# A change to a kernel

A Trainium2 kernel in raw Bass. Each change is traced through the code before it is run; then its result is given, and at the end why.

## The inputs

From the reference program:

~~~python
kernel_name = 'mk_vit_tower_cls_d2_tok_img768_r4_384d76'
~~~

The reference program's inputs, by name, type and shape:

~~~text
x: float32 [4, 3, 512, 192]
cls_tok: float32 [1, 1, 192]
L0_tok_freq_bands: float32 [6]
L0_tok_W: float32 [192, 6912]
L0_attn_norm1_w: float32 [192]
L0_attn_w_in: float32 [192, 780]
L0_attn_conv_w: float32 [384, 4]
L0_attn_w_bc: float32 [384, 96]
L0_attn_D_skip: float32 [6]
L0_attn_w_out: float32 [384, 192]
L0_attn_norm2_w: float32 [192]
L0_attn_ff_w1: float32 [192, 768]
L0_attn_ff_b1: float32 [768]
L0_attn_ff_w2: float32 [768, 192]
L0_attn_ff_b2: float32 [192]
L0_ffn_ln1_g: float32 [192]
L0_ffn_ln1_b: float32 [192]
L0_ffn_in_proj_w: float32 [576, 192]
L0_ffn_in_proj_b: float32 [576]
L0_ffn_out_proj_w: float32 [192, 192]
L0_ffn_out_proj_b: float32 [192]
L0_ffn_ln2_g: float32 [192]
L0_ffn_ln2_b: float32 [192]
L0_ffn_router_w: float32 [8, 192]
L0_ffn_router_b: float32 [8]
L0_ffn_w1: float32 [8, 192, 768]
L0_ffn_b1: float32 [8, 768]
L0_ffn_w2: float32 [8, 768, 192]
L0_ffn_b2: float32 [8, 192]
L1_attn_W: float32 [4, 192, 192]
L1_attn_b: float32 [4, 192]
L1_attn_bn_gamma: float32 [4, 192]
L1_attn_bn_beta: float32 [4, 192]
L1_attn_bn_mean: float32 [4, 192]
L1_attn_bn_var: float32 [4, 192]
L1_ffn_gumbel_weights: float32 [3]
L1_ffn_n1l_g: float32 [192]
L1_ffn_n1l_b: float32 [192]
L1_ffn_n1s_g: float32 [192]
L1_ffn_n1s_b: float32 [192]
L1_ffn_w_qkv: float32 [192, 576]
L1_ffn_w_proj: float32 [192, 192]
L1_ffn_b_proj: float32 [192]
L1_ffn_n2l_g: float32 [192]
L1_ffn_n2l_b: float32 [192]
L1_ffn_n2s_g: float32 [192]
L1_ffn_n2s_b: float32 [192]
L1_ffn_w_fc1: float32 [192, 768]
L1_ffn_b_fc1: float32 [768]
L1_ffn_w_fc2: float32 [768, 192]
L1_ffn_b_fc2: float32 [192]
~~~

## The kernel

This version passes the check below. Parts that the changes do not touch are left out, as marked.

~~~python
from contextlib import ExitStack
import numpy as np
import concourse.bass as bass
from concourse import mybir
ALU = mybir.AluOpType
ACT = mybir.ActivationFunctionType
F32 = mybir.dt.float32
F16 = mybir.dt.float16
I32 = mybir.dt.int32
X = mybir.AxisListType.X
BATCH, SEQ, D = 4, 512, 192
T = SEQ + 1
NT = BATCH * T
TT = 114
NTILE = NT // TT
CW = 3 * TT
NCH = NT // CW
DH = D // 2
NW = SEQ * 3 * D * BATCH // (BATCH * SEQ)
NB2 = 12
HEADS, HD = 12, 16
FF = 4 * D
NF = FF // 128
EXPERTS = 8
DIN, SH, ST, SP = 384, 6, 8, 64
L = 57
NC1 = T // L
NBC = NT // L
LANES = NBC * SH // 2
KT = [(k * TT, min(TT, T - k * TT)) for k in range((T + TT - 1) // TT)]
W_SCALE = 64.0
MAGIC = 12582912.0
TWO_PI = 6.283185
HALF_PI = 1.5707963
CONST = {}
def _constants():
# ... lines 37 to 43 stand in the diff
    parts.append(("swap", swap))
    parts.append(("h48", (p // 8)[:, None] == np.arange(SH)[None]))
    for z in range(2):
        parts.append((f"sel{z}", ((p % SH)[:, None] == (q // 16)[None]) & (((q // 8) % 2) == z)[None]))
    parts.append(("bc", (p // SH)[:, None] == np.arange(NBC // 2)[None]))
    parts.append(("kv", (p // HD)[:, None] == (q // HD)[None]))
    parts.append(("rank", np.broadcast_to(EXPERTS - np.arange(EXPERTS), (128, EXPERTS))))
    at, cols = 0, []
    for name, a in parts:
        CONST[name] = (at, a.shape[1])
        at += a.shape[1]
        cols.append(np.asarray(a, np.float32))
    return np.ascontiguousarray(np.concatenate(cols, 1))
CONSTANTS = _constants()
class Own:
    def __init__(self, eng, sem):
        self.eng, self.sem, self.n = eng, sem, 0
    def did(self, ins):
        self.n += 1
        ins.then_inc(self.sem, 1)
        return ins
    def wait(self, but=0):
        if self.n > but:
            self.eng.wait_ge(self.sem, self.n - but)
class Core:
    def __init__(self, nc, ins):
        self.nc, self.ins, self.sems = nc, ins, []
        self.stored = nc.alloc_semaphore("out_stored")
        self.pair = [nc.alloc_psum_tensor(f"banks{2 * i}{2 * i + 1}", [128, 1024], F32) for i in range(4)]
        self.bank = [self.pair[i // 2][:, i % 2 * 512:(i % 2 + 1) * 512] for i in range(8)]
    def sem(self, name):
        self.sems.append(self.nc.alloc_semaphore(name))
        return self.sems[-1]
    def layer_end(self):
        self.nc.all_engine_barrier()
        self.nc.clear_and_free_semaphores(self.sems)
        self.nc.all_engine_barrier()
        self.sems = []
    def sb(self, ctx, name, shape, dt=F32):
        return ctx.enter_context(self.nc.sbuf_tensor(name, shape, dt))
    def const(self, name, rows=128):
        at, n = CONST[name]
        return self.consts[0:rows, at:at + n]
def bc(ap, shape):
    return ap.broadcast_to(shape)
def load_shared(c, out_ctx):
    nc = c.nc
    c.consts = c.sb(out_ctx, "consts", [128, CONSTANTS.shape[1]])
    c.ones = c.sb(out_ctx, "ones", [128, 512])
    c.hN = c.sb(out_ctx, "hN", [128, NTILE, D])
    loaded, ones_set = c.sem("consts_loaded"), c.sem("ones_set")
    with nc.Block() as block:
        @block.sync
        def _(sp):
            sp.dma_start(c.consts[:, :], c.ins["consts"]).then_inc(loaded, 16)
            sp.wait_ge(loaded, 16)
        @block.vector
        def _(dve):
            dve.memset(c.ones[:, :], 1.0).then_inc(ones_set, 1)
            dve.wait_ge(ones_set, 1)
def layer_buffers(c, ctx):
    c.xN = c.sb(ctx, "xN", [128, NTILE, D])
    c.xT = c.sb(ctx, "xT", [128, 2, NT])
    ones_row = c.sem("ones_row")
    with c.nc.Block() as block:
        @block.vector
        def _(dve):
            dve.memset(c.xT[DH:DH + 1, :, :], 1.0).then_inc(ones_row, 1)
def tok_features(c):
    nc = c.nc
    NCC = 5
    REST = NW % 128
    CC = [(k * 128, min(128, NW - k * 128)) for k in range(NCC)]
    HALF = NT // 2
    with ExitStack() as ctx:
        wT = c.sb(ctx, "tok_wT", [128, 2, NCC, NB2, D], F16)
        rT = c.sb(ctx, "raw_T", [128, NCC, NT])
        freq = c.sb(ctx, "freq", [128, 9])
        with ExitStack() as early:
            w = c.sb(early, "tok_w", [DH, 2, NW * NB2])
# ... lines 124 to 128 left out
            for i in range(BATCH):
                for k, (c0, n) in enumerate(CC):
                    jobs.append(("raw", i, k, n))
            for k, (c0, n) in enumerate(CC):
                for f in range(0, NB2, 2):
                    jobs.append(("w", k, f, n))
# ... lines 135 to 139 left out
            with nc.Block() as block:
                @block.sync
                def _(sp):
                    for b in range(BATCH):
# ... lines 144 to 155 left out
                def _(pe):
                    pe.wait_ge(raw_in, 16 * BATCH)
                    idn = c.const("ident")
                    for n, (kind, a, k, m) in enumerate(jobs):
# ... lines 160 to 170 left out
                        else:
                            if n == BATCH * NCC:
                                pe.wait_ge(w_in, 32)
                            c0 = CC[a][0]
                            for f in range(2):
                                for o in range(2):
                                    s = c0 * NB2 + k + f
                                    src = w[:, o, s:s + (m - 1) * NB2 + 1:NB2]
                                    idw = c.const("ident", DH)[:, 0:DH]
# ... lines 180 to 188 left out
                def _(dve):
                    for b in range(BATCH):
# ... lines 191 to 205 left out
                def _(act):
                    for n, (kind, b, k, m) in enumerate(jobs):
# ... lines 208 to 210 left out
                        act.copy(rT[:, k, b * T + 1:(b + 1) * T], c.bank[n % 8][:, :]).then_inc(ev[1], 1)
# ... lines 212 to 222 left out
        steps = [(hf, k, f, wf) for hf in range(2)
                 for k, f, wf in [(k, f, f) for k in range(NCC - 1) for f in range(6)]
                 + [(NCC - 1, 6 + p, 2 * p) for p in range(3)]]
        per = len(steps) // 2
        with nc.Block() as block:
# ... lines 228 to 233 left out
            def _(dve):
# ... lines 235 to 241 left out
                for n, (hf, k, f, wf) in enumerate(steps):
# ... lines 243 to 258 left out
                low_part(dve, len(steps) - 1, 1)
                write_h(1)
            @block.scalar
            def _(act):
                def high_parts(n):
# ... lines 264 to 267 left out
                    act.copy(fh[:, s, :, 0, :], feat[:, s, :, :]).then_inc(fhigh, 1)
                for n in range(len(steps)):
# ... lines 270 to 279 left out
            def _(pool):
                for n in range(len(steps)):
                    low_part(pool, n, 0)
            @block.tensor
            def _(pe):
                for n, (hf, k, f, wf) in enumerate(steps):
# ... lines 286 to 289 left out
                    for z, y in ((0, 0), (0, 1), (1, 0)):
                        for q in range(2):
                            if z:
                                pe.wait_ge(flow[q], n + 1)
                            for t in range(9):
                                ins = pe.matmul(c.bank[t // 2][0:TT, (t % 2) * D:(t % 2 + 1) * D],
                                                fh[:, s, q, z, t * TT:(t + 1) * TT], wT[:, y, k, 6 * q + wf, :],
                                                start=(n % per == 0 and q == z == y == 0 and t % 2 == 0),
                                                stop=(n % per == per - 1 and q == z == 1), skip_group_check=True)
# ... lines 299 to 303 left out
            def _(sp):
                sp.wait_ge(out_v, 18)
                for b in range(BATCH):
                    t, r = divmod(b * T, TT)
                    sp.dma_start(c.hN[r:r + 1, t, :], c.ins["cls_tok"][0]).then_inc(cls_in, 16)
                sp.wait_ge(cls_in, 16 * BATCH)
# ... lines 310 to 323 left out
def norm(c, name, outer, kind, gains, biases=None, residual=False, split=None):
    nc = c.nc
    with ExitStack() as ctx:
# ... lines 327 to 333 left out
        own_s, gb_in = c.sem(name + "_v_own"), c.sem(name + "_gains_in")
# ... lines 335 to 340 left out
        both = bool(outer and kind)
# ... lines 342 to 351 left out
        with nc.Block() as block:
# ... lines 353 to 362 left out
            def copy_out(eng, par):
                if n_dma:
                    eng.wait_ge(gb_in, 16 * n_dma)
                for n in range(2 * NCH):
# ... lines 367 to 390 left out
                    if split and par == 1:
                        eng.wait_ge(ev[0], ch + 1)
                        eng.wait_ge(ev[1], ch + 1)
                        cols = slice(ch * CW, (ch + 1) * CW)
                        eng.copy(split.h[:, 0:2, cols], split.x[:, :, cols]).then_inc(high, 1)
            def low_part(eng, ch, o):
                eng.wait_ge(high, ch + 1)
                cols, r = slice(ch * CW, (ch + 1) * CW), (128, 64)[o]
# ... lines 399 to 406 left out
            def _(dve):
                own = Own(dve, own_s)
# ... lines 409 to 474 left out
            def _(pe):
                for n in range(2 * NCH):
# ... lines 477 to 480 left out
                    for i in range(3):
                        for p0, c0, k in spans[o]:
                            ps = c.bank[n % 8][p0:p0 + k, i * TT:(i + 1) * TT]
                            y, idn = src[0:TT, 3 * ch + i, c0:c0 + k], c.const("ident", TT)[:, 0:TT]
                            ins = pe.matmul(ps, y, idn, start=True, stop=True) if p0 else pe.transpose(ps, y, idn)
                    ins.then_inc(tp, 1)
def mixer(c):
    with ExitStack() as ctx:
# ... lines 489 to 499 left out
        acT = c.sb(ctx, "C_start_T", [96, NT])
        place = [c.xT[:, o, :].bitcast(F16) for o in range(2)]
        half = Halves()
        half.b = place[0][0:112, 0:NT]
        half.ch = place[0][0:112, NT:2 * NT]
        half.cl = place[1][0:48, 0:NT]
        half.spare = place[1][0:48, NT:2 * NT]
        half.wh = c.sb(ctx, "B_end_high", [128, NBC * 96], F16)
        half.wl = c.sb(ctx, "B_end_low", [L, NBC * 96], F16)
        with ExitStack() as inner:
            mixer_bc(c, inner, raw, gs, ab, zx, acT, half)
        with ExitStack() as inner:
            mixer_chain(c, inner, sg, vT, gs, acT, half, de)
# ... lines 513 to 516 left out
def to_tokens(c, name, loads, terms, row, into=None, spike=None):
# ... lines 518 to 554 left out
def mixer_project(c, sg, vT, coef):
    nc = c.nc
    PROJ = 2 * DIN + 2 * SH
    S3 = T // 3
    with ExitStack() as ctx:
        vpad = c.sb(ctx, "v_padded", [128, 3, BATCH, T + 3])
# ... lines 561 to 567 left out
        pad0, own_s, conv = c.sem("v_pad_zeroed"), c.sem("mixp_v_own"), c.sem("convolved")
        pdone, pcopy, a1, a2 = c.sem("params_done"), c.sem("params_copied"), c.sem("params_act"), c.sem("params_max")
        qs, qt, silu = c.sem("lane_ready"), c.sem("lane_transposed"), c.sem("u_done")
        jobs = [(g, m, b, s) for m in range(3) for b in range(BATCH) for s in range(3) for g in (1, 0)]
        with nc.Block() as block:
# ... lines 573 to 578 left out
            def _(pe):
                pe.wait_ge(w_in, 16)
                for i in range(NBC):
                    for o in range(2):
                        ins = pe.matmul(c.bank[7][0:L, i * 2 * SH:(i + 1) * 2 * SH],
                                        c.xT[0:DH, o, i * L:(i + 1) * L], w[:, o, 2 * DIN:PROJ],
                                        start=(o == 0), stop=(o == 1))
                ins.then_inc(pdone, 1)
                for n, (g, m, b, s) in enumerate(jobs):
                    if n >= 6:
                        pe.wait_ge(ev[n % 2], (n - 6) // 2 + 1)
                    for o in range(2):
                        ins = pe.matmul(c.bank[n % 6][:, 0:S3], w[:, o, g * DIN + m * 128:g * DIN + (m + 1) * 128],
# ... lines 592 to 594 left out
                    if n == len(jobs) // 2:
                        pe.wait_ge(qs, 1)
                        for q in range(3):
                            for g2 in range(2):
                                at = (q * 2 + g2) * L
                                ins = pe.transpose(c.bank[6][0:LANES, at:at + L],
                                                   q3[0:L, q, g2 * LANES:(g2 + 1) * LANES],
                                                   c.const("ident", L)[:, 0:L])
                        ins.then_inc(qt, 1)
            @block.scalar
            def _(act):
# ... lines 606 to 610 left out
                def silu_u(i):
                    m, b = divmod(i, BATCH)
# ... lines 613 to 624 left out
            def _(dve):
                own = Own(dve, own_s)
# ... lines 627 to 633 left out
                def convolve(m, b):
                    o = vT[:, m, b * T:(b + 1) * T]
                    dve.wait_ge(ev[0], 3 * (m * BATCH + b + 1))
# ... lines 637 to 675 left out
def mixer_responses(c, ctx, coef, gs, ab, zx, de, vT, raw):
# ... lines 677 to 684 left out
    own_s, masked = c.sem("scan_steps"), c.sem("lane_masked_ready")
# ... lines 686 to 692 left out
    per = [min(5, NBC - 5 * i) for i in range(8)]
    def bc_range(i):
        return slice(i * 480, i * 480 + per[i] * 96)
    def bc_after(n):
        return n // 3 if n % 3 == 2 and n // 3 < 8 else None
    with nc.Block() as block:
# ... lines 699 to 702 left out
        def _(dve):
            own = Own(dve, own_s)
# ... lines 705 to 733 left out
            for q in range(2):
                vals = [zb[0:P, q, 0:1], g[0:P, q, L - 1, 1:2], g[0:P, q, L - 1, 0:1], zb[0:P, q, 1:2]]
                for j, v in enumerate(vals):
                    dve.tensor_scalar(r[0:P, q, j, :], c.const("bc", P), v, None, ALU.mult).then_inc(masked, 1)
# ... lines 738 to 744 left out
        def _(act):
            for n, (q, t0) in enumerate(jobs):
                k = min(4, L - t0)
                act.wait_ge(tp, n + 1)
                act.copy(gs[0:L, t0:t0 + k, q * P:(q + 1) * P],
                         c.bank[n % 6][0:L, 0:k * P].rearrange("p (a b) -> p a b", a=k)).then_inc(ev, 1)
                i = bc_after(n)
                if i is not None:
                    act.wait_ge(done, i + 1)
                    act.copy(raw[0:L, bc_range(i)], c.bank[6 + i % 2][0:L, 0:per[i] * 96]).then_inc(moved, 1)
        @block.tensor
        def _(pe):
            idn = c.const("ident", P)[:, 0:P]
            for n, (q, t0) in enumerate(jobs):
# ... lines 759 to 761 left out
                pe.wait_ge(own_s, scan_count(t0 + k - 1))
# ... lines 763 to 788 left out
            for j in range(2):
                for q in range(2):
                    at = 256 + j * NBC + q * (NBC // 2)
                    for z in range(2):
                        ins = pe.matmul(c.bank[7][0:96, at:at + NBC // 2], c.const(f"sel{z}", P), r[0:P, q, 2 * j + z, :],
# ... lines 794 to 797 left out
def mixer_bc(c, ctx, raw, gs, ab, zx, acT, half):
# ... lines 799 to 807 left out
    own_s = c.sem("bc_own")
    sm, rt, nd = c.sem("bc_sums"), c.sem("bc_roots"), c.sem("bc_normed_ready")
    names = ("zeroed", "transposed", "high", "low", "start_copied", "end_ready", "end_high", "end_low")
    zeroed, tp, high, low, acd, bwd, bwh, bwl = (c.sem("bc_" + q) for q in names)
    per = [min(5, NBC - 5 * i) for i in range(8)]
    jobs = [(kind, i) for kind in (2, 0, 1) for i in range(0, NBC, 8)]
    with nc.Block() as block:
        @block.tensor
        def _(pe):
            for n, (kind, i) in enumerate(jobs):
# ... lines 818 to 826 left out
                for j in range(i, i + k):
                    src = (bcn[0:L, kind, j * SH:(j + 1) * SH, :].rearrange("p a b -> p (a b)") if kind < 2 else
                           ac[0:L, j * SH:(j + 1) * SH, :, :].rearrange("p a b c -> p (a b c)"))
                    ins = pe.transpose(c.bank[n % 8][0:rows, (j - i) * L:(j - i + 1) * L], src,
                                       c.const("ident", L)[:, 0:L])
                ins.then_inc(tp, 1)
        def job(n):
            kind, i = jobs[n]
            k = min(8, NBC - i)
            return kind, slice(i * L, (i + k) * L), c.bank[n % 8][:, 0:k * L]
        @block.gpsimd
        def _(pool):
            pool.memset(half.b[32:64, :], 0.0).then_inc(zeroed, 1)
            pool.memset(half.ch[32:64, :], 0.0).then_inc(zeroed, 1)
            pool.memset(half.wh[32:64, :], 0.0).then_inc(zeroed, 1)
            pool.wait_ge(bwh, 2)
            pool.tensor_tensor(half.wl[:, :], bwf, half.wh[0:L, :], ALU.subtract).then_inc(bwl, 1)
        @block.scalar
        def _(act):
            act.activation(bcn[0:L].rearrange("p a b c -> p (a b c)"), raw[:, :], ACT.Square).then_inc(squares, 1)
            act.wait_ge(sm, 1)
            act.activation(sr[0:L, :], ss[0:L, :], ACT.Sqrt).then_inc(rt, 1)
            act.wait_ge(zeroed, 3)
            for n in range(len(jobs)):
                kind, cols, ps = job(n)
                if n == len(jobs) - 1:
                    act.wait_ge(bwd, 2)
                    act.copy(half.wh[0:L, :], bwf).then_inc(bwh, 1)
                    act.copy(half.wh[64:64 + L, :], bwf).then_inc(bwh, 1)
                act.wait_ge(tp, n + 1)
                if kind == 0:
                    act.copy(half.b[0:48, cols], ps[0:48]).then_inc(high, 1)
                elif kind == 1:
                    act.copy(half.ch[0:48, cols], ps[0:48]).then_inc(high, 1)
                    act.copy(half.ch[64:112, cols], ps[0:48]).then_inc(high, 1)
                else:
                    act.copy(acT[:, cols], ps[0:96]).then_inc(acd, 1)
        @block.vector
        def _(dve):
            own = Own(dve, own_s)
            dve.wait_ge(squares, 1)
            own.did(dve.tensor_reduce(ss[0:L, :], bcn[0:L].rearrange("p a b c -> p (a b) c"), X, ALU.add))
            own.wait()
            dve.tensor_scalar(ss[0:L, :], ss[0:L, :], 1e-12, None, ALU.add).then_inc(sm, 1)
            dve.wait_ge(rt, 1)
            own.did(dve.reciprocal(ss[0:L, :], sr[0:L, :]))
            own.wait()
            for i in range(8):
                k = per[i] * SH
                dve.tensor_tensor(bcn[0:L, :, i * 30:i * 30 + k, :].rearrange("p z g n -> p g z n"),
                                  raw[0:L, i * 480:i * 480 + k * 2 * ST].rearrange("p (g z n) -> p g z n", z=2, n=ST),
                                  ss[0:L, i * 60:i * 60 + 2 * k].rearrange("p (g z) -> p g z", z=2).unsqueeze(3)
                                  .broadcast_to((L, k, 2, ST)), ALU.mult).then_inc(nd, 1)
            dve.wait_ge(nd, 8)
            for z in range(2):
                dve.tensor_tensor(ac[:, :, z, :], bcn[0:L, 1, :, :],
                                  ab[0:L, z, :].unsqueeze(2).broadcast_to((L, NG, ST)), ALU.mult).then_inc(nd, 1)
            def low_part(n):
                kind, cols, ps = job(n)
                dve.wait_ge(high, n - 4 if kind == 0 else 5 + 2 * (n - 9))
                if kind == 0:
                    dst, hi = half.b[64:112, cols], half.b[0:48, cols]
                else:
                    dst, hi = half.cl[:, cols], half.ch[0:48, cols]
                dve.tensor_tensor(dst, ps[0:48], hi, ALU.subtract).then_inc(low, 1)
            for n in range(5, 10):
                low_part(n)
            dve.wait_ge(nd, 10)
            dve.wait_ge(tp, 5)
            for z in range(2):
                end = zx[0:L, :] if z == 0 else gs[0:L, L - 1, :]
                dve.tensor_tensor(bw[:, :, z, :], bcn[0:L, 0, :, :],
                                  end.unsqueeze(2).broadcast_to((L, NG, ST)), ALU.mult).then_inc(bwd, 1)
            for n in range(10, len(jobs)):
                low_part(n)
def mixer_chain(c, ctx, sg, vT, gs, acT, half, de):
    nc = c.nc
    LOW = 64
    cbh = c.sb(ctx, "C_by_head_high", [112, 2, SH, L], F16)
    cbl = half.spare[:, 0:2 * SH * L].rearrange("p (s h t) -> p s h t", s=2, h=SH)
    mask = c.sb(ctx, "head_mask", [112, SH], F16)
    u = c.sb(ctx, "u_halves", [128, 2, DIN], F16)
    wt = c.sb(ctx, "mix_matrix", [L, 2, SH, L])
    wh = c.sb(ctx, "mix_matrix_high", [128, 2, SH, L], F16)
# ... lines 911 to 924 stand in the diff
    with nc.Block() as block:
        @block.sync
        def _(sp):
            for e in range(2):
                for k in range(3):
                    h = 2 * k + e
                    sp.dma_start(dsk[64 * e:64 * e + 64, k:k + 1], c.ins["L0_attn_D_skip"][h:h + 1].rearrange(
                        "(a n) -> a n", a=1).broadcast_to((64, 1))).then_inc(d_in, 16)
        @block.gpsimd
        def _(pool):
            pool.memset(u[32:64, :, :], 0.0).then_inc(init, 1)
            pool.memset(wh[32:64, :, :, :], 0.0).then_inc(init, 1)
            pool.memset(mask[32:64, :], 0.0).then_inc(init, 1)
            pool.wait_ge(init, 3)
            pool.tensor_copy(mask[0:48, :], c.const("h48", 48)).then_inc(init, 1)
            pool.wait_ge(init, 4)
            pool.tensor_copy(mask[64:112, :], c.const("h48", 48)).then_inc(init, 1)
            pool.wait_ge(init, 5)
            for n, (ch, b, bc_) in enumerate(steps):
                cols = slice(bc_ * L, (bc_ + 1) * L)
                if n >= 2:
                    pool.wait_ge(cb_done, n - 1)
                pool.tensor_tensor(cbh[:, n % 2, :, :], half.ch[:, cols].unsqueeze(1).broadcast_to((112, SH, L)),
                                   mask[:, :].unsqueeze(2).broadcast_to((112, SH, L)), ALU.mult).then_inc(cbd_ready, 1)
                if n:
                    pool.wait_ge(cbd_ready, 2 * n)
                pool.wait_ge(cbd_ready, 2 * n + 1)
                pool.tensor_tensor(cbl[:, n % 2, :, :], half.cl[:, cols].unsqueeze(1).broadcast_to((48, SH, L)),
                                   mask[0:48, :].unsqueeze(2).broadcast_to((48, SH, L)), ALU.mult
                                   ).then_inc(cbd_ready, 1)
                pool.wait_ge(cbd_ready, 2 * n + 2)
                if n < last:
                    if n >= 2:
                        pool.wait_ge(s_done, n - 1)
                    for z, m in ((0, c.const("ident", 96)[:, 0:96]), (1, c.const("swap", 96))):
                        pool.tensor_tensor(tq[:, z, :], m, de[:, z, bc_:bc_ + 1].broadcast_to((96, 96)),
                                           ALU.mult).then_inc(tm_parts, 1)
                    pool.wait_ge(tm_parts, 2 * n + 2)
                    pool.tensor_tensor(tm[:, n % 2, :], tq[:, 0, :], tq[:, 1, :], ALU.add
                                       ).then_inc(tm_ready, 1)
                    pool.wait_ge(tm_ready, n + 1)
# ... lines 966 to 977 stand in the diff
        @block.tensor
        def _(pe):
            def prepare(n):
                ch, b, bc_ = steps[n]
                cols = slice(bc_ * L, (bc_ + 1) * L)
                if n >= 2:
                    pe.wait_ge(u_low, n - 1)
                for k in range(3):
                    ins = pe.transpose(c.bank[n % 2][0:L, k * 128:(k + 1) * 128], vT[:, k, cols], c.const("ident"))
                ins.then_inc(u_t, 1)
                pe.wait_ge(cbd_ready, 2 * n + 2)
                if n >= 2:
                    pe.wait_ge(wt_ready, n - 1)
                ps = c.bank[2 + n % 2][0:L, 0:SH * L]
                pe.matmul(ps, half.b[:, cols], cbh[:, n % 2, :, :].rearrange("p a b -> p (a b)"),
                          start=True, stop=False)
                pe.matmul(ps, half.b[0:48, cols], cbl[:, n % 2, :, :].rearrange("p a b -> p (a b)"),
                          start=False, stop=True).then_inc(cb_done, 1)
            prepare(0)
            for n, (ch, b, bc_) in enumerate(steps):
                if n + 1 < N:
                    prepare(n + 1)
                ybank, sbank = c.bank[4 + n % 2], c.bank[6 + n % 2]
                if n >= 2:
                    pe.wait_ge(y_used, 3 * (n - 1))
                if ch:
# ... lines 1004 to 1023 stand in the diff
                        us = u[:, n % 2, h * SP:(h + 1) * SP]
                        pe.matmul(ps, us[0:LOW + L], wh[0:LOW + L, n % 2, h, :],
                                  start=(ch == 0), stop=False, skip_group_check=True)
                        ins = pe.matmul(ps, us[0:L], wl[:, n % 2, h, :], start=False, stop=True,
                                        skip_group_check=True)
                ins.then_inc(y_done, 1)
        @block.vector
        def _(dve):
            own = Own(dve, own_s)
            def prepare(n):
                ch, b, bc_ = steps[n]
                dve.wait_ge(u_high, n + 1)
                if n >= 2:
                    dve.wait_ge(y_done, n - 1)
                dve.tensor_tensor(u[LOW:LOW + L, n % 2, :], c.bank[n % 2][0:L, 0:DIN], u[0:L, n % 2, :], ALU.subtract
                                  ).then_inc(u_low, 1)
                dve.wait_ge(cb_done, n + 1)
                if n >= 2:
                    dve.wait_ge(wt_high, 2 * (n - 1))
                dve.tensor_tensor(wt[:, n % 2, :, :],
                                  c.bank[2 + n % 2][0:L, 0:SH * L].rearrange("p (a b) -> p a b", a=SH),
                                  gs[0:L, :, bc_ * SH:(bc_ + 1) * SH].rearrange("p t h -> p h t"),
                                  ALU.mult).then_inc(wt_ready, 1)
            def low_part(n):
# ... lines 1048 to 1053 stand in the diff
            for n, (ch, b, bc_) in enumerate(steps):
                if n + 1 < N:
                    prepare(n + 1)
                if n < last:
# ... lines 1058 to 1064 stand in the diff
                dve.wait_ge(y_done, n + 1)
                for k in range(3):
                    dve.scalar_tensor_tensor(yd[:, n % 2, k, :], vT[:, k, bc_ * L:(bc_ + 1) * L], dsk[:, k:k + 1],
                                             c.bank[4 + n % 2][:, k * L:(k + 1) * L], ALU.mult, ALU.add
                                             ).then_inc(y_used, 1)
                dve.wait_ge(y_used, 3 * (n + 1))
                o = sg[:, :, bc_ * L:(bc_ + 1) * L]
                own.did(dve.tensor_tensor(o, yd[:, n % 2, :, :], o, ALU.mult))
def mlps(c, name, x, variants, func):
    nc = c.nc
    with ExitStack() as ctx:
        w1f = c.sb(ctx, name + "_w1_in", [128, 2, FF])
        w2f = c.sb(ctx, name + "_w2_in", [128, NF, D])
        w1 = c.sb(ctx, name + "_w1", [128, 2, 3, FF], F16)
        w2 = c.sb(ctx, name + "_w2", [128, 2, NF, 2, D], F16)
        b1 = c.sb(ctx, name + "_b1", [128, 2, NF])
        b2 = c.sb(ctx, name + "_b2", [128, 2, D])
        hid = c.sb(ctx, name + "_hidden", [128, 2, NF, CW])
        hh = c.sb(ctx, name + "_hidden_halves", [128, 2, 2, NF, CW], F16)
        part = c.sb(ctx, name + "_sum", [128, 2, D])
        w1_in, w2_in = c.sem(name + "_w1_loaded"), c.sem(name + "_w2_loaded")
        b_in = [c.sem(name + "_b_in0"), c.sem(name + "_b_in1")]
        w_high, w_scaled, w_split = c.sem(name + "_w_high"), c.sem(name + "_w_scaled"), c.sem(name + "_w_split")
        up, act_done, high, low, down, own_s, added = (
            c.sem(name + q) for q in ("_up", "_act", "_high", "_low", "_down", "_part_own", "_added"))
        sets = [va for k, va in enumerate(variants) if k == 0 or va["w1"] is not variants[k - 1]["w1"]]
        jobs = [(va, next(u for u, su in enumerate(sets) if su["w1"] is va["w1"]), ch)
                for va in variants for ch in va["chunks"]]
        first, final = {}, {}
        for n, (va, u, ch) in enumerate(jobs):
            first.setdefault(u, n)
            final[u] = n
        F2 = NF // 2
        with nc.Block() as block:
            @block.sync
            def _(sp):
                for v, va in enumerate(sets):
                    s = v % 2
                    if v:
                        sp.wait_ge(w_split, 3 * v)
                    w = va["w1"]
                    sp.dma_start(w1f[:, 0, :], w[0:128, :]).then_inc(w1_in, 16)
                    for p in (0, 64):
                        sp.dma_start(w1f[p:p + 64, 1, :], w[128:D, :]).then_inc(w1_in, 16)
                    sp.dma_start(w2f[:, :, :], va["w2"].rearrange("(f p) n -> p f n", p=128)).then_inc(w2_in, 16)
                    if v >= 2:
                        sp.wait_ge(act_done, NF * (final[v - 2] + 1))
                        sp.wait_ge(added, 3 * (final[v - 2] + 1))
                    sp.dma_start(b1[:, s, :], va["b1"].rearrange("(f p) -> p f", p=128),
                                 allow_slow_non_contiguous=True).then_inc(b_in[s], 16)
                    sp.dma_start(b2[:, s, :], va["b2"].rearrange("(a n) -> a n", a=1).broadcast_to((128, D))
                                 ).then_inc(b_in[s], 16)
            def split_weights(v, hi_eng, scale, lo_eng):
                s = v % 2
                highs = [(w1[:, s, 0:2, :], w1f[:, :, :], w1_in, 48), (w2[:, s, :, 0, :], w2f[:, :, :], w2_in, 16)]
                lows = [(w1[:, s, 2, :], w1f[:, 0, :], w1[:, s, 0, :], 1),
                        (w1[64:128, s, 1, :], w1f[64:128, 1, :], w1[64:128, s, 1, :], 1),
                        (w2[:, s, :, 1, :], w2f[:, :, :], w2[:, s, :, 0, :], 2)]
                if hi_eng is not None:
                    if v >= 2:
                        hi_eng.wait_ge(down, 3 * (final[v - 2] + 1))
                    for dst, src, loaded, per in highs:
                        hi_eng.wait_ge(loaded, per * (v + 1))
                        scale(dst, src).then_inc(w_high, 1)
                if lo_eng is not None:
                    if hi_eng is not None:
                        for src, need in ((w1f, 1), (w2f, 2)):
                            lo_eng.wait_ge(w_high, 2 * v + need)
                            lo_eng.tensor_scalar(src[:, :, :], src[:, :, :], W_SCALE, None, ALU.mult
                                                 ).then_inc(w_scaled, 1)
                    for k, (dst, a, b, need) in enumerate(lows):
                        lo_eng.wait_ge(w_high, 2 * v + need)
                        if hi_eng is not None:
                            lo_eng.wait_ge(w_scaled, 2 * (v - 1) + need)
                        if k:
                            lo_eng.wait_ge(w_split, 3 * v + k)
                        if hi_eng is not None:
                            ins = lo_eng.tensor_tensor(dst, a, b, ALU.subtract)
                        else:
                            ins = lo_eng.scalar_tensor_tensor(dst, a, W_SCALE, b, ALU.mult, ALU.subtract)
# ... lines 1145 to 1150 left out
            def _(pe):
# ... lines 1152 to 1166 left out
                for n, (va, v, ch) in enumerate(jobs):
# ... lines 1168 to 1171 left out
                    for i in range(3):
# ... lines 1173 to 1176 left out
                        t = slice(i * TT, (i + 1) * TT)
                        for f in range(NF):
                            def high_products():
                                return pe.matmul(ps, hh[:, n % 2, 0, f, t], w2[:, s, f, :, 0:cols],
                                                 start=(f == 0), stop=(f == NF - 1), skip_group_check=True)
                            if f == 0:
                                high_products()
                            pe.matmul(ps[:, 0, :], hh[:, n % 2, 1, f, t], w2[:, s, f, 0, 0:cols],
                                      start=False, stop=False, skip_group_check=True)
# ... lines 1186 to 1189 left out
            def _(act):
                split_weights(0, act, lambda dst, src: act.activation(dst, src, ACT.Copy, scale=W_SCALE), None)
                for n, (va, v, ch) in enumerate(jobs):
# ... lines 1193 to 1197 left out
                    for f in range(NF):
# ... lines 1199 to 1202 left out
                        if f % 2:
                            act.wait_ge(act_done, m + 1)
                            act.copy(hh[:, n % 2, 0, f - 1:f + 1, :], hid[:, n % 2, f - 1:f + 1, :]).then_inc(high, 1)
            @block.vector
            def _(dve):
                own = Own(dve, own_s)
# ... lines 1209 to 1240 left out
def qkv(c, name, source, bias, q2, kT, v):
    nc = c.nc
    E2 = 64
    with ExitStack() as ctx:
        w = c.sb(ctx, name + "_w", [DH + 1, 2, 3 * D])
        wrow = c.sb(ctx, name + "_rows", [DH, 6, D]) if bias is not None else None
        parts = c.sb(ctx, name + "_parts", [128, 2, 2, HEADS, E2], F16)
# ... lines 1248 to 1252 left out
        tiles = [(b, k) for b in range(BATCH) for k in range(len(KT))]
# ... lines 1254 to 1259 left out
        with nc.Block() as block:
# ... lines 1261 to 1268 left out
            def _(pool):
                pool.memset(parts[:, :, 0, :, :], 0.0).then_inc(init, 1)
                pool.memset(parts[:, :, 1, :, :], 0.0).then_inc(init, 1)
                pool.tensor_copy(idh[:, :], c.const("ident")).then_inc(init, 1)
                pool.memset(v[:, :, :, :, HD:2 * HD], 1.0).then_inc(init, 1)
                pool.wait_ge(init, 4)
                pool.memset(parts[:, :, 1, :, 32:33], -1.0).then_inc(init, 1)
                for n in range(N):
                    m = cols(n)[1]
                    pool.wait_ge(high, n + 1)
                    for z, at in ((0, 33), (1, 16)):
                        pool.tensor_copy(parts[0:m, n % 2, z, :, at:at + HD], parts[0:m, n % 2, z, :, 0:HD]
                                         ).then_inc(again, 1)
            @block.tensor
            def _(pe):
                if bias is not None:
                    pe.wait_ge(w_in, 16)
                    for a in range(6):
                        for o in range(2):
                            ins = pe.transpose(c.bank[a][0:DH, o * DH:(o + 1) * DH],
                                               wrow[:, a, o * DH:(o + 1) * DH], c.const("ident", DH)[:, 0:DH])
# ... lines 1290 to 1312 left out
                for n in range(N):
# ... lines 1314 to 1321 left out
                    for z in range(2):
                        for g in range(HEADS // 2):
                            ins = pe.transpose(turned_bank(n, z)[:, g * TT:g * TT + m],
                                               parts[0:m, n % 2, z, 2 * g:2 * g + 2, :].rearrange("p h e -> p (h e)"),
# ... lines 1326 to 1331 left out
            def _(act):
                act.wait_ge(init, 5)
                for n in range(N + 1):
                    if n < N:
# ... lines 1336 to 1340 left out
                        act.copy(parts[0:m, n % 2, :, :, 0:HD],
# ... lines 1342 to 1344 left out
                        act.copy(v[0:m, b, k, :, 0:HD], c.bank[2 + n % 2][0:m, 0:D].rearrange("p (h e) -> p h e", e=HD)
                                 ).then_inc(v_out, 1)
                    if n:
                        at, m = cols(n - 1)
                        act.wait_ge(turned, 2 * n - 1)
                        for e in range(2):
                            act.copy(q2[64 * e:64 * e + 64, :, e, at:at + m], turned_view(n - 1, 0, 64 * e, 64 * e + 64)
                                     ).then_inc(q_out, 1)
            @block.vector
            def _(dve):
# ... lines 1355 to 1362 left out
                for n in range(N + 1):
                    if n < N:
# ... lines 1365 to 1367 left out
                        for z, to in ((0, 16), (1, 33)):
                            dve.tensor_tensor(parts[0:m, n % 2, z, :, to:to + HD], ps[:, z, :, :],
                                              parts[0:m, n % 2, z, :, 0:HD], ALU.subtract).then_inc(low, 1)
# ... lines 1371 to 1377 left out
def attention(c, name, q2, kT, v, aT):
# ... lines 1379 to 1383 left out
    groups = [(b, j) for b in range(BATCH) for j in range(3)]
    G = len(groups)
    with ExitStack() as ctx:
# ... lines 1387 to 1413 left out
        def copy_max(eng, copy, g, gi):
# ... lines 1415 to 1417 left out
            for e in range(2):
                r = 64 * e + 32
                copy(q2[r:r + 1, 2 * j + gi, e, b * T:(b + 1) * T], bank[r:r + 1, 0:T]).then_inc(mc[gi], 1)
        with nc.Block() as block:
            @block.gpsimd
            def _(pool):
                pool.tensor_copy(idh[:, :], c.const("ident")).then_inc(init, 1)
# ... lines 1425 to 1521 left out
            def _(act):
                def copy_sums(n):
# ... lines 1524 to 1528 left out
                    act.copy(aT[:, j, at:at + HALF], acc[:, 0:HALF]).then_inc(copied, 1)
                copy_max(act, act.copy, 0, 0)
                turned_in = {turn_of(("m", g, 0)): g for g in range(1, G)}
                for n in range(G * NB):
# ... lines 1533 to 1541 left out
                    if n in turned_in:
                        copy_max(act, act.copy, turned_in[n], 0)
# ... lines 1544 to 1553 left out
def attention_layer(c, name, w_qkv, b_qkv, project):
    with ExitStack() as ctx:
        aT = c.sb(ctx, name + "_aT", [128, 3, NT])
        with ExitStack() as inner:
            q2 = c.sb(inner, name + "_q2", [128, HEADS // 2, 2, NT], F16)
            kT = c.sb(inner, name + "_kT", [128, HEADS // 2, NT], F16)
            v = c.sb(inner, name + "_v", [128, BATCH, len(KT), HEADS, 2 * HD])
# ... lines 1561 to 1563 left out
def heads_out(c, name, aT, weights):
    nc = c.nc
    with ExitStack() as ctx:
# ... lines 1567 to 1571 left out
        with nc.Block() as block:
# ... lines 1573 to 1576 left out
            def _(pe):
                for n in range(NTILE + 2):
                    if n < NTILE:
                        if n >= 3:
                            pe.wait_ge(divided, n - 2)
                        for j in range(3):
                            ins = pe.transpose(c.bank[n % 3][0:TT, j * 128:(j + 1) * 128],
                                               aT[:, j, n * TT:(n + 1) * TT], c.const("ident"))
                        ins.then_inc(tokens, 1)
                    i = n - 1
                    if 0 <= i < NTILE:
# ... lines 1588 to 1590 left out
                        for k in range(2):
                            ins = pe.transpose(c.bank[3 + i % 2][0:DH, k * TT:(k + 1) * TT],
                                               o[0:TT, i % 2, k * DH:(k + 1) * DH], c.const("ident", TT)[:, 0:TT])
# ... lines 1594 to 1607 left out
            def _(act):
                for i in range(NTILE):
# ... lines 1610 to 1612 left out
                    act.copy(oT[0:DH, i % 2, :, :], c.bank[3 + i % 2][0:DH, 0:2 * TT].rearrange("p (k t) -> p k t", k=2)
# ... lines 1614 to 1634 left out
def out_proj0(c, ctx, aT):
    nc = c.nc
    row = c.sb(ctx, "outp_rows", [DH, 2, D])
    w = c.sb(ctx, "outp_w", [DH + 1, 2, D])
    w_in, b_in, tp, placed = (c.sem("outp_w" + x) for x in ("_in", "_bias_in", "_turned", "_placed"))
    with nc.Block() as block:
# ... lines 1641 to 1653 left out
        def _(pe):
            pe.wait_ge(w_in, 16)
            for o in range(2):
                for a in range(2):
                    ins = pe.transpose(c.bank[o][0:DH, a * DH:(a + 1) * DH], row[:, a, o * DH:(o + 1) * DH],
                                       c.const("ident", DH)[:, 0:DH])
                ins.then_inc(tp, 1)
    heads_out(c, "outp", aT, lambda i: w)
def route(c, x, comb):
    nc = c.nc
    E = EXPERTS
    with ExitStack() as ctx:
        row = c.sb(ctx, "router_rows", [E, D])
# ... lines 1667 to 1675 left out
        own_s, shifted, exped = c.sem("route_own"), c.sem("logits_shifted"), c.sem("router_exp")
        chunk, biased = c.sem("logits_chunk"), c.sem("logits_biased")
        with nc.Block() as block:
# ... lines 1679 to 1683 left out
            def _(pe):
                pe.wait_ge(w_in, 32)
                for o, k in ((0, 128), (1, 64)):
                    ins = pe.transpose(c.bank[1][0:k, o * E:(o + 1) * E], row[:, o * 128:o * 128 + k],
                                       c.const("ident", E)[:, 0:E])
# ... lines 1689 to 1695 left out
                for i in range(NTILE):
                    pe.wait_ge(biased, i // 3 + 1)
                    ins = pe.transpose(c.bank[0][0:TT, i * E:(i + 1) * E], lT[:, i * TT:(i + 1) * TT],
                                       c.const("ident", E)[:, 0:E])
# ... lines 1700 to 1710 left out
            def _(dve):
                own = Own(dve, own_s)
# ... lines 1713 to 1722 left out
                rank = c.const("rank", TT).unsqueeze(1).broadcast_to((TT, NTILE, E))
# ... lines 1724 to 1762 left out
def spiking(c):
    nc = c.nc
    NK, S3 = len(KT), T // 3
    with ExitStack() as ctx:
        wT = c.sb(ctx, "sp_wT", [DH + 1, 4, 2, D])
        qs = c.sb(ctx, "q_spikes", [DH, 2, NT], F16)
        ks = c.sb(ctx, "k_spikes", [128, BATCH, NK, D], F16)
        vs = c.sb(ctx, "v_spikes", [128, BATCH, NK, D], F16)
        kv = c.sb(ctx, "kv_counts", [DH, BATCH, 2, DH], F16)
        x3 = c.sb(ctx, "xa_spikes", [DH + 1, 2, NT])
        with ExitStack() as early:
# ... lines 1774 to 1777 left out
            w_in, var_r, sq_r, own_s = c.sem("sp_in"), c.sem("sp_var"), c.sem("sp_sqrt"), c.sem("sp_own")
            scaled, tp, placed = c.sem("sp_scaled"), c.sem("sp_turned"), c.sem("sp_placed")
            with nc.Block() as block:
# ... lines 1781 to 1797 left out
                def _(dve):
                    own = Own(dve, own_s)
# ... lines 1800 to 1823 left out
                def _(pe):
                    pe.wait_ge(scaled, 8)
                    for n in range(8):
                        w, o = divmod(n, 2)
                        for a in range(2):
                            ins = pe.transpose(c.bank[n][0:DH, a * DH:(a + 1) * DH], wr[:, w, a, o * DH:(o + 1) * DH],
                                               c.const("ident", DH)[:, 0:DH])
                        ins.then_inc(tp, 1)
        kjobs = [("kv", w, b, k) for w in (1, 2) for b in range(BATCH) for k in range(NK)]
        qjobs = [("q", m, ch, 0) for m in range(2) for ch in range(NCH)]
        cjobs = [("count", b, m, 0) for b in range(BATCH) for m in range(2)]
        xjobs = [("x", b, m, s) for b in range(BATCH) for m in range(2) for s in range(3)]
        jobs = kjobs + qjobs + cjobs + xjobs
        done, spiked, x3_ones = c.sem("sp_done"), c.sem("sp_spiked"), c.sem("sp_ones")
        with nc.Block() as block:
# ... lines 1839 to 1871 left out
            def _(dve):
                for n, (kind, a, b, k) in enumerate(jobs):
# ... lines 1874 to 1880 left out
                    elif kind == "count":
                        ins = dve.tensor_tensor(kv[:, a, b, :], bank[0:DH, 0:DH], c.const("kv", DH), ALU.mult)
# ... lines 1883 to 1890 left out
def small_proj(c, g, ctx, aT):
    nc = c.nc
    w = c.sb(ctx, "proj_w", [DH + 1, 2, 2, D])
    w_in, own_s = c.sem("proj_in"), c.sem("proj_own")
    with nc.Block() as block:
# ... lines 1896 to 1902 left out
        def _(dve):
            own = Own(dve, own_s)
# ... lines 1905 to 1914 left out
    half = NTILE // 2
    heads_out(c, "proj", aT, lambda i: w[:, i // half, :, :])
def last_mlps(c, g, x):
# ... lines 1918 to 1921 left out
    for k in range(3):
        variants.append(dict(w, terms=terms[k], n=WIDTHS[k], gain=lambda t, k=k: g[0:TT, k:k + 1],
                             chunks=range(NCH // 2, NCH)))
    mlps(c, "last", x, variants, ACT.Gelu)
def write_out(c, out):
    nc = c.nc
    summed, stored = c.sem("out_summed"), c.stored
    with nc.Block() as block:
        @block.vector
        def _(dve):
            for k in range(3):
                s = slice(6 * k, 6 * k + 6)
                dve.tensor_tensor(c.hN[0:TT, s, :], c.hN[0:TT, s, :], c.xN[0:TT, s, :], ALU.add).then_inc(summed, 1)
        @block.sync
        def _(sp):
            view = out.rearrange("b t d -> (b t) d").rearrange("(i p) d -> p i d", p=TT)
            for k in range(3):
                s = slice(6 * k, 6 * k + 6)
# ... lines 1940 to 1993 left out
def kernel(**inputs):
# ... lines 1995 to 1999 left out
    arrays, ins = {}, {}
# ... lines 2001 to 2003 left out
        ins[name] = nc.dram_tensor(f"in_{name}_dram", a.shape, _mybir.dt.from_np(a.dtype), kind="ExternalInput").ap()
    out = nc.dram_tensor("out_0_dram", (BATCH, T, D), F32, kind="ExternalOutput").ap()
# ... lines 2006 to 2008 left out
~~~

## The check

Each version is built for the chip and then run in the instruction-level simulator with its race detector on. The run must end, and the outputs must be finite and agree with the reference within bounds. A version can fail by a data race, a semaphore race, a deadlock, NaN or inf, wrong values, a read of memory that it has not written, or a refusal by the build. The simulator fills memory that was never written with NaN and refuses most reads of bytes that still belong to an earlier tile.

## Change 1, to the kernel above

~~~diff
--- before.py
+++ after.py
@@ -37,7 +37,7 @@
     p = np.arange(128)
     parts = [("ident", np.eye(128))]
     row_h, row_z, row_n = p // 16, (p // 8) % 2, p % 8
-    parts.append(("bd", (row_h[:, None] == (np.arange(DIN) // SP)[None]) & (p < 96)[:, None]))
+    parts.append(("bd", row_h[:, None] % 2 == (p // SP)[None]))
     q = np.arange(96)
     swap = np.zeros((128, 96))
     swap[q, (q // 16) * 16 + (1 - (q // 8) % 2) * 8 + q % 8] = 1
@@ -911,14 +911,15 @@
     wl = c.sb(ctx, "mix_matrix_low", [L, 2, SH, L], F16)
     tm = c.sb(ctx, "transition", [96, 2, 96])
     tq = c.sb(ctx, "transition_part", [96, 2, 96])
-    state = c.sb(ctx, "state", [96, BATCH, 2, DIN])
+    state = c.sb(ctx, "state", [96, BATCH, 2, 2 * SP])
     yd = c.sb(ctx, "y_plus_Du", [128, 2, 3, L])
     dsk = c.sb(ctx, "D_skip", [128, 3])
     names = ["chain_set", "cbd_ready", "u_transposed", "u_high", "u_low", "cb_done", "wt_ready", "wt_high", "wt_low",
              "y_done", "y_used", "tm_parts", "tm_ready", "state_done", "state_ready"]
     (init, cbd_ready, u_t, u_high, u_low, cb_done, wt_ready, wt_high, wt_low, y_done, y_used, tm_parts, tm_ready,
      s_done, s_ready) = map(c.sem, names)
-    d_in, own_s = c.sem("D_skip_in"), c.sem("chain_own")
+    d_in, own_s, ac_ready, a3_set = (c.sem(q) for q in ("D_skip_in", "chain_own", "C_start_placed", "a3_zeroed"))
+    a3 = c.sb(ctx, "C_start_apart", [96, 2, 3, L])
     N = NBC
     steps = [(ch, b, b * NC1 + ch) for ch in range(NC1) for b in range(BATCH)]
     last = N - BATCH
@@ -966,12 +967,17 @@
         @block.scalar
         def _(act):
             act.wait_ge(init, 2)
+            act.wait_ge(a3_set, 1)
             for n in range(N):
                 act.wait_ge(u_t, n + 1)
                 if n >= 2:
                     act.wait_ge(y_done, n - 1)
                     act.wait_ge(s_done, min(n - 1, last))
                 act.copy(u[0:L, n % 2, :], c.bank[n % 2][0:L, 0:DIN]).then_inc(u_high, 1)
+                bc_ = steps[n][2]
+                for k in range(3):
+                    r = slice(32 * k, 32 * k + 32)
+                    act.copy(a3[r, n % 2, k, :], acT[r, bc_ * L:(bc_ + 1) * L]).then_inc(ac_ready, 1)
                 act.wait_ge(wt_ready, n + 1)
                 for r in (0, LOW):
                     act.copy(wh[r:r + L, n % 2, :, :], wt[:, n % 2, :, :]).then_inc(wt_high, 1)
@@ -1004,20 +1010,27 @@
                     pe.wait_ge(s_ready, n - BATCH + 1)
                 pe.wait_ge(u_low, n + 1)
                 if n < last:
-                    ps = sbank[0:96, 0:DIN]
                     if ch:
                         pe.wait_ge(tm_ready, n + 1)
-                        pe.matmul(ps, tm[:, n % 2, :], state[:, b, (ch - 1) % 2, :], start=True, stop=False)
-                    pe.matmul(ps, half.wh[0:LOW + L, bc_ * 96:(bc_ + 1) * 96], u[0:LOW + L, n % 2, :],
-                              start=(ch == 0), stop=False)
-                    pe.matmul(ps, half.wl[:, bc_ * 96:(bc_ + 1) * 96], u[0:L, n % 2, :],
-                              start=False, stop=True).then_inc(s_done, 1)
+                    for j in range(3):
+                        r, uc = slice(32 * j, 32 * j + 32), slice(j * 128, (j + 1) * 128)
+                        ps, wc = sbank[r, 0:2 * SP], slice(bc_ * 96 + 32 * j, bc_ * 96 + 32 * j + 32)
+                        if ch:
+                            pe.matmul(ps, tm[r, n % 2, r], state[r, b, (ch - 1) % 2, :], start=True, stop=False,
+                                      skip_group_check=True)
+                        pe.matmul(ps, half.wh[0:LOW + L, wc], u[0:LOW + L, n % 2, uc],
+                                  start=(ch == 0), stop=False, skip_group_check=True)
+                        ins = pe.matmul(ps, half.wl[:, wc], u[0:L, n % 2, uc],
+                                        start=False, stop=True, skip_group_check=True)
+                    ins.then_inc(s_done, 1)
                 pe.wait_ge(wt_high, 2 * (n + 1))
                 pe.wait_ge(wt_low, n + 1)
+                if ch:
+                    pe.wait_ge(ac_ready, 3 * (n + 1))
+                    pe.matmul(ybank[:, 0:3 * L], state[:, b, (ch - 1) % 2, :],
+                              a3[:, n % 2, :, :].rearrange("p k t -> p (k t)"),
+                              start=True, stop=False, skip_group_check=True)
                 for k in range(3):
-                    if ch:
-                        pe.matmul(ybank[:, k * L:(k + 1) * L], state[:, b, (ch - 1) % 2, k * 128:(k + 1) * 128],
-                                  acT[:, bc_ * L:(bc_ + 1) * L], start=True, stop=False, skip_group_check=True)
                     for e in range(2):
                         h = 2 * k + e
                         ps = ybank[64 * e:64 * e + 64, k * L:(k + 1) * L]
@@ -1048,6 +1061,7 @@
                 dve.wait_ge(wt_high, 2 * (n + 1))
                 dve.tensor_tensor(wl[:, n % 2, :, :], wt[:, n % 2, :, :], wh[0:L, n % 2, :, :], ALU.subtract
                                   ).then_inc(wt_low, 1)
+            dve.memset(a3[:, :, :, :], 0.0).then_inc(a3_set, 1)
             dve.wait_ge(d_in, 96)
             prepare(0)
             low_part(0)
@@ -1058,7 +1072,7 @@
                     dve.wait_ge(s_done, n + 1)
                     if ch >= 2:
                         dve.wait_ge(y_done, n - BATCH + 1)
-                    dve.tensor_tensor(state[:, b, ch % 2, :], c.bank[6 + n % 2][0:96, 0:DIN], c.const("bd", 96),
+                    dve.tensor_tensor(state[:, b, ch % 2, :], c.bank[6 + n % 2][0:96, 0:2 * SP], c.const("bd", 96),
                                       ALU.mult).then_inc(s_ready, 1)
                 if n + 1 < N:
                     low_part(n + 1)
~~~

### Trace

1. The diff, in order.
- `"bd"` goes from a 384-column mask to `row_h[:, None] % 2 == (p // SP)[None]`, which is 128x128.
- `state` goes from [96, 4, 2, 384] to [96, 4, 2, 128].
- New are semaphores `ac_ready` and `a3_set`, and buffer `a3` [96, 2, 3, 57] fp32.
- ACT gains a wait on `a3_set` and three copies from `acT` into `a3[:, n % 2]` per step.
- PE splits the state product into three 32-row blocks in bank 6 + n % 2, and merges three y state products into one in bank 4 + n % 2.
- DVE gains a memset of `a3`. Its state evacuation now reads 128 columns.

2. Numbers: L = 57, NC1 = 9, NBC = N = 36, `last` = 32. Steps 0..3 have ch = 0 and steps 32..35 have ch = 8.

3. Is the compact state the same data? A row is 16*head + 8*z + n. Rows 32j..32j+31 hold heads 2j and 2j+1. In the old layout the kept columns for those rows were 128j..128j+127. The new mask keeps columns 0..63 for even heads and 64..127 for odd ones, which is those 128 columns shifted by 128j. `%` binds tighter than `==`, so the mask is as meant. `c.const("bd", 96)` is [96, 128], matching `c.bank[6 + n % 2][0:96, 0:2 * SP]` and the state slice. The other constants are found by name, and `CONST` positions are recomputed. The "rows below 96" term is gone, but only rows 0..95 are taken.

4. Do the three blocks compute the old product? `tm` is built from `ident` and `swap`. `swap` maps q to the same 16-group, so `tm` is block diagonal in 16s and `tm[r, n % 2, r]` loses nothing. For j = 1, `wc` is bc_*96+32..+63, the weights of heads 2 and 3, and `uc` is 128..255, the channels of heads 2 and 3. Shapes: lhsT [121, 32], rhs [121, 128], output [32, 128]. The low product is K = 57 for both operands. All agree. Cross-head values inside a block are finite and multiplied by zero in the mask, so they do not re-enter through `tm`.

5. Accumulation flags in sbank. At ch = 0, `start=(ch == 0)` on the high product clears its own quadrant j and the low one adds. At ch > 0 the `tm` product starts and the two others add. The Trainium skill's PSUM page says a first matmul clears one bank over the quadrants it writes. M = 32 at partitions 0, 32, 64 touches exactly one quadrant each, so block j+1 does not clear block j. DVE reads rows 0..95, all of them written.

6. Are the tile positions legal and safe? Operands start at partition 0, 32 or 64, and outputs at 0, 32 or 64. The `tm` product for j = 2 sits on row group 2 and column group 2. The instruction before it is the low product for j = 1, on row groups 0..1 and column group 1, in the same bank. Could that collide? The skill's PSUM page reports a PE-to-PE collision for different row tiles of one tiling mode in one bank x quadrant, and says different column tiles may share a bank. Here the quadrants and column tiles differ. Next, the j = 2 `tm` product and the 121-row high product do share quadrant 2, but the second spans the row group of the first, so they are not disjoint row tiles. The skill gives no measurement for that mixed case. This remains a small doubt.

7. The merged y product. lhsT is `state[:, b, (ch - 1) % 2, :]`, [96, 128]; rhs is `a3` viewed as [96, 171]; output is `ybank[:, 0:171]`, within one bank. Column block k of `a3` is nonzero only in rows 32k..32k+31. Output partition p in block k therefore sums rows of head 2k + p//64, the head that the old slice gave. `start=True` sets the bits on all 171 columns and four quadrants, and the following products with `start=(ch == 0)` false add. Being issued once ahead of the loop, it clears nothing that was accumulated. At ch = 0 the head products start as before.

8. Who writes `a3` first? DVE's `memset(a3[:, :, :, :], 0.0)` increments `a3_set`; ACT waits for 1 before its first copy. PE's first read is at n = 4 after `ac_ready` >= 15. ACT adds three per step, including ch = 0 steps, so 15 is reached after step 4's copies. At n = 35 it needs 108 = 3*36. Only ACT increments it, in order. The zeros reach PE through `a3_set` and then `ac_ready`.

9. Reuse of `a3`. At n = 6 ACT rewrites slot 0, read by PE at n = 4. ACT first waits `y_done` >= 5, which is step 4's last matmul, after the `a3` product in PE order. At n = 2 or 3 the slot was written at n = 0 or 1 and PE never waited `ac_ready` for those. Is that ACT write-after-write ordered? ACT's `wh` copies at n = 0 follow its `a3` copies; PE waits `wt_high` >= 2 before step 0's y products, and ACT at n = 2 waits `y_done` >= 1. This takes a later ACT instruction's increment to cover earlier ones; the skill calls the ACT queue strict FIFO. The sbank reuse also leans on such an order: PE rewrites bank 6 at n after `y_used` >= 3*(n-1), which DVE raises after its state read at n-2. The chain holds.

10. State and `tm` lifetimes. At n = 4 PE waits `s_ready` >= 1 (n - BATCH + 1), the write by step 0. At n = 35 it waits 32, all 32 writes. DVE's overwrite at ch >= 2 waits `y_done` >= n-3, covering step n-4's `a3` product that read that slot. `s_done` now comes from `ins` of j = 2, after all three blocks, once per step. Pool's rewrite of `tm` and ACT's of `u` still wait on it with unchanged counts.

11. Deadlock? The memset precedes every DVE wait. ACT's copies add no wait inside the loop and come before `wt_ready`. PE's `ac_ready` wait at n needs ACT copies that follow `u_high` at n, which PE already needed through `u_low`. No new cycle arises.

12. `acT` is fp32 [96, NT], filled in the earlier `mixer_bc` block and alive in the outer context. ACT slices of 32 partitions at 0, 32 and 64 with equal input and output starts are legal. Space falls: state saves 8192 bytes and the mask 1024, against 1368 for `a3`.

13. Weighing. No certain fault was found. The riskiest new access is ACT's overwrite of `a3[r, n % 2, k, :]`, closed by `act.wait_ge(y_done, n - 1)`; the remaining doubt is the mixed row-tile sizes in one bank. The forecast is a pass.

Verdict before the run: it passes the check (chance of passing: 86 in 100).

### Result

The version passed the check.

## Why change 1 passed

A near version failed with a data race:

~~~text
PsumBankConflict: PSUM bank conflict (core 0): PE WRITE(banks45) and the earlier PE WRITE(banks45) both use PSUM bank 4, partitions 0-31, and nothing orders them: the earlier instruction is PE instruction #3848 and engine PE is only synchronized with PE instructions through #3821. PSUM collision: two Tensor Engine matmuls from different row tiles (stationary operands at SBUF partitions 0 and 32, tiling mode 32x128) write the same PSUM bank quadrant (partitions 0-127 and 0-127) without ordering. The PE array runs different row tiles of one tiling mode concurrently; on trn2 this is NRT error 1004 (PSUM_COLLISION) at 4 or more fp32 columns per matmul and silently wrong sums at 1-2 columns.
[cut]
~~~

From that version to this one (the hunks that bear on the fault; 2 others are left out):

~~~diff
--- before.py
+++ after.py
@@ -973,4 +975,8 @@
                     act.wait_ge(s_done, min(n - 1, last))
                 act.copy(u[0:L, n % 2, :], c.bank[n % 2][0:L, 0:DIN]).then_inc(u_high, 1)
+                bc_ = steps[n][2]
+                for k in range(3):
+                    r = slice(32 * k, 32 * k + 32)
+                    act.copy(a3[r, n % 2, k, :], acT[r, bc_ * L:(bc_ + 1) * L]).then_inc(ac_ready, 1)
                 act.wait_ge(wt_ready, n + 1)
                 for r in (0, LOW):
@@ -1020,9 +1026,10 @@
                 pe.wait_ge(wt_high, 2 * (n + 1))
                 pe.wait_ge(wt_low, n + 1)
+                if ch:
+                    pe.wait_ge(ac_ready, 3 * (n + 1))
+                    pe.matmul(ybank[:, 0:3 * L], state[:, b, (ch - 1) % 2, :],
+                              a3[:, n % 2, :, :].rearrange("p k t -> p (k t)"),
+                              start=True, stop=False, skip_group_check=True)
                 for k in range(3):
-                    if ch:
-                        r = slice(32 * k, 32 * k + 32)
-                        pe.matmul(ybank[:, k * L:(k + 1) * L], state[r, b, (ch - 1) % 2, :],
-                                  acT[r, bc_ * L:(bc_ + 1) * L], start=True, stop=False, skip_group_check=True)
                     for e in range(2):
                         h = 2 * k + e
@@ -1055,4 +1062,5 @@
                 dve.tensor_tensor(wl[:, n % 2, :, :], wt[:, n % 2, :, :], wh[0:L, n % 2, :, :], ALU.subtract
                                   ).then_inc(wt_low, 1)
+            dve.memset(a3[:, :, :, :], 0.0).then_inc(a3_set, 1)
             dve.wait_ge(d_in, 96)
             prepare(0)
~~~

A stationary operand that starts at SBUF partition 32 or 64 runs on its own row tile. The message and the Trainium skill's PSUM page agree on the rule: two different row tiles of one tiling mode may not write one bank and quadrant unordered.

The near version broke this with `state[r, b, (ch - 1) % 2, :]`, `r = slice(32 * k, 32 * k + 32)`. Its three products have K = 32 and M = 128, so each writes all four quadrants of `ybank`, from row tiles 0, 32 and 64. The message names bank 4, partitions 0 and 32 and mode 32x128, so the pair is likely k = 0 and k = 1. The head products between them did not count as ordering.

This version issues one product, `state[:, b, (ch - 1) % 2, :]`, K = 96 from partition 0. The rows stay apart by data instead: DVE zeroes `a3`, and ACT fills only rows 32k..32k+31 of column block k. The head products in that bank also start at partition 0.

The state update still uses row tiles 0, 32 and 64 through `tm[r, n % 2, r]`. Its outputs are `sbank[r, 0:2 * SP]`, so each row tile keeps to its own quadrant. The other products there start at partition 0 and have 121 or 57 rows, hence another tiling mode. The checker accepted this; on a chip it is not run.

The trace in hindsight. The forecast was right. Step 6 brought in the deciding rule, and step 7 showed that the merged product gives the old sums. Recounted and holding: 15 and 108 for `ac_ready`, `y_done` >= 5 at n = 6, 32 for `s_ready`, and 8192 + 1024 bytes freed against 1368.

The gap is coverage. Step 6 applied the rule only to `sbank`, and there to the neighbours of the j = 2 product, without naming the two `tm` products of j = 0 and j = 1. No step asked why the y product had to stay whole, although that is where the near version failed. Step 13 ranked the reuse of `a3` as riskiest instead. The checker raised nothing on the mixed tile sizes of step 6; for a chip that doubt stays open. No step rested on left-out lines.

To carry over. When a matmul is split by contraction rows into operands starting at partitions 0, 32 and 64, list the output quadrants of each row tile. Splits that write disjoint quadrants keep the rule, while splits with M = 128 into one bank break it unless something orders them.
